# A change to a kernel

A Trainium2 kernel in Tile for eight cores. Each change is traced through the code before it is run; then its result is given, and at the end why.

## The inputs

From the reference program:

~~~python
kernel_name = 'mk_xattn_ffn_d1_seqx_r8_068f8f'
~~~

The reference program's inputs, by name, type and shape, before any split over the cores:

~~~text
x: bfloat16 [8, 128, 512]
ctx_4096: bfloat16 [8, 128, 512]
L0_xattn_Wq: bfloat16 [512, 4096]
L0_xattn_Wk: bfloat16 [512, 512]
L0_xattn_Wv: bfloat16 [512, 512]
L0_xattn_Wo: bfloat16 [4096, 512]
L0_ffn_w_gate: bfloat16 [1376, 512]
L0_ffn_w_up: bfloat16 [1376, 512]
L0_ffn_w_down: bfloat16 [512, 1376]
~~~

## The kernel

This version passes the check below.

~~~python
from concourse import mybir
from concourse.libnrt import PhysicalAddress
from concourse.masks import make_identity
from concourse.replica_groups import get_dma_mask_from_physical, logical_to_physical_core_id
F32 = mybir.dt.float32
BF16 = mybir.dt.bfloat16
U16 = mybir.dt.uint16
I32 = mybir.dt.int32
I16 = mybir.dt.int16
ALU = mybir.AluOpType
ACTF = mybir.ActivationFunctionType
AX = mybir.AxisListType
H = 512
I_ALL = 1376
IS = I_ALL // 8
NCH = 11
ISP = IS + 4
IW = NCH * 128
WGU = 4 * 2 * ISP
WDC = NCH * 64
QMAX = 65535.0
MAGIC = 12582912.0
EPS = 1e-5
ATT_SCALE = 1.0 / (128.0 ** 0.5)
def input_shard_spec():
    ax = ("core_a", "core_b", "hbm")
    return {
        "x": (ax, None, None),
        "ctx_4096": (ax, None, None),
        "L0_ffn_w_gate": (ax, None),
        "L0_ffn_w_up": (ax, None),
        "L0_ffn_w_down": (ax, None),
    }
def kernel(tc, ins, outs):
    nc = tc.nc
    groups = [list(range(8))]
    out = outs[0]
    with (
        tc.sbuf_pool(name="const", bufs=1) as cst,
        tc.sbuf_pool(name="big", bufs=1) as big,
    ):
        wsend = big.tile([128, WGU], BF16, name="wsend")
        wdsend = big.tile([128, WDC], BF16, name="wdsend")
        wall = big.tile([128, 8, WGU], BF16, name="wall")
        wdall = big.tile([128, 8, WDC], BF16, name="wdall")
        rx = [big.tile([n, 9, 1], F32, name=f"rx{i}") for i, n in enumerate((2, 2, 6))]
        osend = [big.tile([128, H // 2], BF16, name=f"osend{i}") for i in range(2)]
        oall = [big.tile([128, 7, H // 2], BF16, name=f"oall{i}") for i in range(2)]
        xt = big.tile([128, H], BF16, name="xt")
        ct = big.tile([128, H], BF16, name="ct")
        wk = big.tile([128, 4, 512], BF16, name="wk")
        wv = big.tile([128, 4, 512], BF16, name="wv")
        wq = [big.tile([128, 4, 1024], BF16, name=f"wq{g}") for g in range(4)]
        wo = [big.tile([128, 8, 512], BF16, name=f"wo{g}") for g in range(4)]
        wgu_n = big.tile([128, 3, 512], BF16, name="wgu_n")
        wd_n = big.tile([128, 704], BF16, name="wd_n")
        wz = big.tile([128, 256], BF16, name="wz")
        nc.vector.memset(wz[:], 0.0)
        nc.vector.memset(wgu_n[:, 2, :], 0.0)
        kview = ins["L0_xattn_Wk"][:, :].rearrange("(c p) n -> p c n", p=128)
        vview = ins["L0_xattn_Wv"][:, :].rearrange("(c p) n -> p c n", p=128)
        qview = ins["L0_xattn_Wq"][:, :].rearrange("(c p) n -> p c n", p=128)
        oview = ins["L0_xattn_Wo"][:, :].rearrange("(h p) n -> p h n", p=128)
        wg_d, wu_d, wd_d = ins["L0_ffn_w_gate"], ins["L0_ffn_w_up"], ins["L0_ffn_w_down"]
        nc.sync.dma_start(out=xt[:], in_=ins["x"][0])
        nc.scalar.dma_start(out=ct[:], in_=ins["ctx_4096"][0])
        nc.sync.dma_start(out=wk[:, :, 0:256], in_=kview[:, :, 0:256])
        nc.scalar.dma_start(out=wk[:, :, 256:512], in_=kview[:, :, 256:512])
        nc.sync.dma_start(out=wq[0][:, :, 0:512], in_=qview[:, :, 0:512])
        nc.sync.dma_start(out=wv[:], in_=vview)
        nc.sync.dma_start(out=wgu_n[:, 0, :], in_=wg_d[0:128, :])
        nc.sync.dma_start(out=wq[0][:, :, 512:1024], in_=qview[:, :, 512:1024])
        nc.sync.dma_start(out=wgu_n[:, 1, :], in_=wu_d[0:128, :])
        for g in range(3):
            for lo in (0, 512):
                nc.sync.dma_start(out=wq[g + 1][:, :, lo:lo + 512],
                                  in_=qview[:, :, (g + 1) * 1024 + lo:(g + 1) * 1024 + lo + 512])
            if g == 0:
                nc.sync.dma_start(out=wgu_n[0:44, 2, :], in_=wg_d[128:IS, :])
                nc.sync.dma_start(out=wgu_n[64:108, 2, :], in_=wu_d[128:IS, :])
            if g == 1:
                nc.sync.dma_start(out=wd_n[0:64, :], in_=wd_d[:, 0:704])
                nc.sync.dma_start(out=wd_n[64:128, :], in_=wd_d[:, I_ALL - 704:I_ALL])
            nc.sync.dma_start(out=wo[g][:], in_=oview[:, g * 8:g * 8 + 8, :])
        nc.sync.dma_start(out=wo[3][:], in_=oview[:, 24:32, :])
        identb = cst.tile([128, 128], BF16, name="identb")
        identf = cst.tile([128, 128], F32, name="identf")
        mask2 = cst.tile([2, 3], F32, name="mask2")
        mask6 = cst.tile([6, 6], F32, name="mask6")
        nhalf = cst.tile([128, 1], F32, name="nhalf")
        make_identity(nc, identb[:])
        make_identity(nc, identf[:])
        nc.gpsimd.memset(nhalf[:], -0.5)
        for r in rx:
            nc.vector.memset(r[:, 8, :], 0.0)
        def ln_stats(src, tag):
            st6 = cst.tile([128, 6], F32, name=f"st6{tag}")
            mv = cst.tile([128, 2], F32, name=f"mv{tag}")
            rstd = cst.tile([128, 1], F32, name=f"rstd{tag}")
            nc.vector.bn_stats(st6[:], src)
            nc.vector.bn_aggr(mv[:], st6[:])
            ve = cst.tile([128, 1], F32, name=f"ve{tag}")
            nc.vector.tensor_scalar(ve[:], mv[:, 1:2], EPS, None, ALU.add)
            nc.gpsimd.tensor_tensor(rstd[:], ve[:], nhalf[:], ALU.pow)
            return mv, rstd
        with tc.manual_schedule(), tc.collective(
            replica_groups=groups,
            sems=11,
            shared_outs=[wall[:], wdall[:], *(r[:, 0:8, :] for r in rx), *(o[:] for o in oall)],
        ) as cc:
            sem_w, sem_d, *sem_x = cc.sems
            sem_o = sem_x[3:9]
            with (
                tc.sbuf_pool(name="att", bufs=2) as att,
                tc.psum_pool(name="pacc", bufs=1) as pacc,
                tc.psum_pool(name="ptr", bufs=2) as ptr,
                tc.psum_pool(name="pmm", bufs=2) as pmm,
                tc.psum_pool(name="psc", bufs=2) as psc,
            ):
                hsT = big.tile([128, 4, 256], BF16, name="hsT")
                def warm_a(n):
                    wp = psc.tile([128, 2, 256], F32, name="ss")
                    for _ in range(n):
                        nc.tensor.matmul(wp[:, 0, :], lhsT=wz[:, 0:128], rhs=wz[:], start=True, stop=True)
                kT = big.tile([128, 4, 256], BF16, name="kT")
                vt = big.tile([128, 2, 512], BF16, name="vt")
                kps = [pmm.tile([128, 512], F32, name="mm") for _ in range(2)]
                def k_proj(t, heads):
                    for kvh in heads:
                        for c in range(4):
                            nc.tensor.matmul(
                                kps[t][:, kvh * 128:(kvh + 1) * 128],
                                lhsT=wk[:, c, kvh * 128:(kvh + 1) * 128],
                                rhs=hsT[:, c, t * 128:(t + 1) * 128], start=c == 0, stop=c == 3)
                warm_a(11)
                tps = ptr.tile([128, 8, 128], BF16, name="tps")
                for c in range(4):
                    nc.tensor.transpose(tps[:, c, :], ct[:, c * 128:(c + 1) * 128], identb[:])
                mv, rstd = ln_stats(xt[:], "a")
                nc.scalar.copy(hsT[:, :, 0:128], tps[:, 0:4, :])
                warm_a(3)
                xn = big.tile([128, H], BF16, name="xn")
                nc.vector.tensor_scalar(xn[:], xt[:], mv[:, 0:1], rstd[:], ALU.subtract, ALU.mult)
                k_proj(0, (0,))
                tps = ptr.tile([128, 8, 128], BF16, name="tps")
                for c in range(4):
                    nc.tensor.transpose(tps[:, c, :], xn[:, c * 128:(c + 1) * 128], identb[:])
                k_proj(0, (1, 2, 3))
                nc.vector.tensor_copy(hsT[:, :, 128:256], tps[:, 0:4, :])
                nc.scalar.copy(kT[:, :, 0:128], kps[0][:].rearrange("p (a b) -> p a b", a=4))
                k_proj(1, range(4))
                nc.scalar.copy(kT[:, :, 128:256], kps[1][:].rearrange("p (a b) -> p a b", a=4))
                nc.vector.memset(mask2[:, 0:1], 1.0 / QMAX)
                nc.vector.tensor_copy(mask2[:, 1:2], identf[0:2, 1:2])
                nc.vector.tensor_copy(mask2[:, 2:3], identf[0:2, 0:1])
                idp = identf[0:6, 0:6].rearrange("p (a b) -> p b a", b=2)
                nc.vector.tensor_copy(mask6[:, 3:6], idp[:, 1, :])
                nc.vector.tensor_tensor(mask6[:, 0:3], idp[:, 0, :], idp[:, 1, :], ALU.add)
                nc.vector.tensor_scalar(mask6[:, 0:3], mask6[:, 0:3], 1.0 / QMAX, None, ALU.mult)
                def v_proj(t, cr=range(4)):
                    if cr[0] == 0:
                        vps[t] = pmm.tile([128, 512], F32, name="mm")
                    for c in cr:
                        nc.tensor.matmul(vps[t][:], lhsT=hsT[:, c, t * 128:(t + 1) * 128],
                                         rhs=wv[:, c, :], start=c == 0, stop=c == 3)
                    if cr[-1] == 3:
                        nc.scalar.copy(vt[:, t, :], vps[t][:])
                vps = {}
                acc = [pacc.tile([128, 512], F32, name=f"acc{hf}")[:, 0:256] for hf in range(2)]
                for hf in range(2):
                    nc.tensor.matmul(acc[hf], lhsT=identb[:], rhs=xt[:, hf * 256:hf * 256 + 256],
                                     start=True, stop=False)
                def q_proj(i, defer=False):
                    qT = att.tile([128, 4, 128], BF16, name="qT", bufs=3)
                    g, b = divmod(i, 2)
                    ps = pmm.tile([128, 512], F32, name="mm")
                    p2 = ptr.tile([128, 8, 128], BF16, name="tps")[:].rearrange("p a b -> p (a b)").bitcast(F32) if i == 1 else ps[:]
                    for j in range(4):
                        hh = b * 4 + j
                        dst = p2 if j > 1 else ps[:]
                        for c in range(4):
                            nc.tensor.matmul(
                                dst[:, j * 128:(j + 1) * 128],
                                lhsT=wq[g][:, c, hh * 128:(hh + 1) * 128],
                                rhs=hsT[:, c, 128:256], start=c == 0, stop=c == 3)
                        if i == 1 and j % 2:
                            nc.vector.tensor_scalar(qT[:, j - 1:j + 1, :].rearrange("p a b -> p (a b)"),
                                                    dst[:, j * 128 - 128:j * 128 + 128], ATT_SCALE, None, ALU.mult)
                            if j == 1:
                                quant_am(1, 0, 4)
                    def evac():
                        if i in (2, 7):
                            nc.vector.tensor_scalar(qT[:].rearrange("p a b -> p (a b)"), ps[:], ATT_SCALE, None, ALU.mult)
                        elif i != 1:
                            nc.scalar.activation(qT[:].rearrange("p a b -> p (a b)"), ps[:], ACTF.Copy, scale=ATT_SCALE)
                    if defer:
                        return qT, evac
                    evac()
                    return qT
                def scores(i, qT, mid=None, half=None, ahalf=None):
                    g = i // 2
                    P = att.tile([128, 4, 256], BF16, name="P", bufs=3)
                    nm = att.tile([128, 4], F32, name="nm", bufs=3)
                    rs = att.tile([128, 4], F32, name="rs", bufs=3)
                    ri = att.tile([128, 4], F32, name="ri", bufs=3)
                    Pn = att.tile([128, 4, 256], BF16, name="Pn", bufs=3)
                    sss = []
                    for b in range(2):
                        ss = psc.tile([128, 2, 256], F32, name="ss")
                        sss.append(ss)
                        for j in range(2):
                            nc.tensor.matmul(ss[:, j, :], lhsT=qT[:, b * 2 + j, :], rhs=kT[:, g, :],
                                             start=True, stop=True)
                        nc.vector.tensor_reduce(nm[:, b * 2:b * 2 + 2], ss[:], AX.X, ALU.max, negate=True)
                        if half and b == 0:
                            half()
                    if mid:
                        mid()
                    for b in range(2):
                        if ahalf and b:
                            ahalf()
                        for j in range(2):
                            h = b * 2 + j
                            nc.scalar.activation(P[:, h, :], sss[b][:, j, :], ACTF.Exp,
                                                 bias=nm[:, h:h + 1], accum_out=rs[:, h:h + 1])
                    def fin(dve=(), act=(), parts=range(2), hook=None):
                        for b in parts:
                            nc.vector.reciprocal(ri[:, b * 2:b * 2 + 2], rs[:, b * 2:b * 2 + 2])
                            if hook and b:
                                hook()
                            for j in range(2):
                                h = b * 2 + j
                                if h in act:
                                    nc.scalar.activation(Pn[:, h, :], P[:, h, :], ACTF.Copy, scale=ri[:, h:h + 1])
                                    continue
                                eng = nc.vector if h in dve else nc.gpsimd
                                eng.tensor_scalar(Pn[:, h, :], P[:, h, :], ri[:, h:h + 1], 1.0,
                                                  ALU.mult, ALU.mult)
                        return Pn
                    return fin
                def flat(ap):
                    return ap.rearrange("p a b -> p (a b)")
                def p_tr(Pn, last=False, flip=0):
                    pT = att.tile([128, 2, 512], BF16, name="pT")
                    tps = ptr.tile([128, 8, 128], BF16, name="tps")
                    tp2 = ptr.tile([128, 8, 128], BF16, name="tps") if last else tps
                    for t in range(2):
                        dst = tp2 if t else tps
                        for j in range(4):
                            nc.tensor.transpose(dst[:, t * 4 + j, :], Pn[:, j, t * 128:(t + 1) * 128], identb[:])
                        if last:
                            (nc.scalar.copy if t ^ flip else nc.vector.tensor_copy)(
                                pT[:, t, :], flat(dst[:, t * 4:t * 4 + 4, :]))
                    if not last:
                        nc.vector.tensor_copy(flat(pT[:]), flat(tps[:]))
                    return pT
                def pv(i, pT, split=False, cp=nc.vector.tensor_copy):
                    g = i // 2
                    oT = att.tile([128, 4, 128], BF16, name="oT")
                    ps = pmm.tile([128, 512], F32, name="mm")
                    if not split:
                        for t in range(2):
                            nc.tensor.matmul(ps[:], lhsT=vt[:, t, g * 128:(g + 1) * 128], rhs=pT[:, t, :],
                                             start=t == 0, stop=t == 1)
                        cp(flat(oT[:]), ps[:])
                        return oT
                    ss = psc.tile([128, 2, 256], F32, name="ss")
                    for hf, dst in enumerate((ps[:, 0:256], ss[:, 0, :])):
                        for t in range(2):
                            nc.tensor.matmul(dst, lhsT=vt[:, t, g * 128:(g + 1) * 128],
                                             rhs=pT[:, t, hf * 256:hf * 256 + 256],
                                             start=t == 0, stop=t == 1)
                        (nc.scalar.copy if hf else nc.vector.tensor_copy)(flat(oT[:, 2 * hf:2 * hf + 2, :]), dst)
                    return oT
                def wo_mm(i, oT, heads=range(4)):
                    g, b = divmod(i, 2)
                    order = [(j, hf) for j in heads for hf in range(2)]
                    if i == 7:
                        order = [(j, hf) for hf in range(2) for j in heads]
                    for j, hf in order:
                        nc.tensor.matmul(acc[hf], lhsT=oT[:, j, :],
                                         rhs=wo[g][:, b * 4 + j, hf * 256:hf * 256 + 256],
                                         start=False, stop=i == 7 and j == 3)
                qw = {}
                def quant_1(k, lo, w):
                    src = (wgu_n[:].rearrange("p a b -> p (a b)") if k < 3 else wd_n[:])[:, lo:lo + w]
                    nb = w // 32
                    am = att.tile([128, nb], F32, name=f"am{k}", bufs=1)
                    sc = att.tile([128, nb], F32, name=f"sc{k}", bufs=1)
                    iv = att.tile([128, nb], F32, name=f"iv{k}", bufs=1)
                    qi = att.tile([128, w], I16, name=f"qi{k}", bufs=1)
                    wf = att.tile([128, w if k < 3 else 848], BF16, name=f"wf{k}", bufs=1)
                    if k == 3:
                        nc.gpsimd.memset(wf[:, 704:848], 0.0)
                        qw["d"] = wf
                        wf = wf[:, 0:704]
                    s3 = src.rearrange("p (n b) -> p n b", b=32)
                    qw[k] = (s3, sc, iv, qi, wf, nb, am)
                def quant_am(k, lo, hi):
                    s3, am = qw[k][0], qw[k][6]
                    nc.vector.tensor_reduce(am[:, lo:hi], s3[:, lo:hi, :], AX.X, ALU.max, apply_absolute_value=True)
                def quant_1b(k):
                    s3, sc, iv, qi, wf, nb, am = qw[k]
                    nc.vector.tensor_scalar(sc[:], am[:], 1.0 / 7.0, 1e-12, ALU.mult, ALU.max)
                def quant_1c(k):
                    s3, sc, iv, qi, wf, nb, am = qw[k]
                    nc.vector.reciprocal(iv[:], sc[:])
                def quant_2(k, eng):
                    s3, sc, iv, qi, wf, nb, _ = qw[k]
                    eng.tensor_tensor(qi[:].rearrange("p (n b) -> p n b", b=32), s3,
                                      iv[:].unsqueeze(2).broadcast_to([128, nb, 32]), ALU.mult)
                def quant_3(k, eng=nc.vector):
                    s3, sc, iv, qi, wf, nb, _ = qw[k]
                    eng.tensor_scalar(qi[:], qi[:], -8.0, 7.0, ALU.max, ALU.min)
                    nc.gpsimd.tensor_tensor(wf[:].rearrange("p (n b) -> p n b", b=32),
                                            qi[:].rearrange("p (n b) -> p n b", b=32),
                                            sc[:].unsqueeze(2).broadcast_to([128, nb, 32]), ALU.mult)
                d4 = wsend[:].rearrange("p (j c u k) -> p c u k j", j=16, c=4, u=2)
                wdp = att.tile([128, 12, 64], BF16, name="wdp", bufs=1)
                def wd_perm(eng):
                    wv4 = wdp[:].rearrange("p k (r j) -> p r k j", j=16)
                    for k0, nk in ((0, 10), (10, 2)):
                        src = qw["d"][:, 16 * k0:16 * k0 + 4 * IS].rearrange("p (r f) -> p r f", f=IS)
                        eng(wv4[:, :, k0:k0 + nk, :],
                            src[:, :, 0:nk * 16].rearrange("p r (k j) -> p r k j", j=16))
                def quant_b(k):
                    wf = qw[k][4]
                    tps = ptr.tile([128, 8, 128], BF16, name="tps")
                    if k < 3:
                        for c in range(4):
                            nc.tensor.transpose(tps[:, c, :], wf[:, c * 128:(c + 1) * 128], identb[:])
                        if k < 2:
                            nc.scalar.copy(d4[:, :, k, 0:8, :],
                                           tps[:, 0:4, :].rearrange("p c (k j) -> p c k j", j=16))
                        else:
                            for u in range(2):
                                nc.scalar.copy(d4[:, :, u, 8:11, :], tps[:, 0:4, u * 64:u * 64 + 48].rearrange(
                                    "p c (k j) -> p c k j", j=16))
                        return
                    tps2 = ptr.tile([128, 8, 128], BF16, name="tps")
                    wdf = wdp[:].rearrange("p k f -> p (k f)")
                    for k in range(NCH):
                        nc.tensor.transpose((tps2 if k > 7 else tps)[:, k % 8, :], wdf[:, k * 64:k * 64 + 128],
                                            identb[:])
                    return tps, tps2
                def wd_evac(tt):
                    d3 = wdsend[:].rearrange("p (k f) -> p k f", k=NCH)
                    for tp, k0, nk in ((tt[0], 0, 8), (tt[1], 8, 3)):
                        for lo in (0, 64):
                            nc.scalar.copy(d3[lo:lo + 64, k0:k0 + nk, :], tp[lo:lo + 64, 0:nk, lo:lo + 64])
                qTs, fin, Pn, oT = {}, {}, {}, None
                qTs[0] = q_proj(0)
                v_proj(0)
                quant_1(0, 0, 512)
                quant_am(0, 0, 16)
                quant_1b(0)
                quant_1c(0)
                quant_2(0, nc.gpsimd)
                quant_3(0, nc.gpsimd)
                fin[0] = scores(0, qTs[0])
                v_proj(1, range(2))
                quant_1(1, 512, 512)
                qTs[1] = q_proj(1)
                quant_am(1, 4, 16)
                v_proj(1, range(2, 4))
                Pn[0] = fin[0](act=(1, 3), dve=(0, 2), hook=lambda: quant_1b(1))
                def q_half():
                    quant_1c(1)
                    quant_2(1, nc.gpsimd)
                def q2():
                    qTs[2] = q_proj(2)
                fin[1] = scores(1, qTs[1], q2, q_half)
                for i in range(4):
                    if i == 0:
                        fin[1](parts=(0,))
                    pT = p_tr(Pn[i])
                    if i == 2:
                        quant_b(1)
                        quant_1(3, 0, 704)
                        quant_am(3, 0, 22)
                        quant_1b(3)
                    if i == 1:
                        quant_1(2, 1024, 512)
                        quant_am(2, 0, 16)
                        quant_1b(2)
                        quant_1c(2)
                    if i == 0:
                        Pn[1] = fin[1](parts=(1,), act=(3,), dve=(2,))
                        qTs[3], q3_evac = q_proj(3, True)
                    else:
                        Pn[i + 1] = fin[i + 1](act=(3,))
                        if i == 1:
                            quant_2(2, nc.gpsimd)
                        if i == 2:
                            quant_3(2)
                            quant_1c(3)
                        if i == 3:
                            quant_3(3)
                    if i == 1:
                        quant_b(0)
                    if oT is not None:
                        wo_mm(i - 1, oT)
                    if i == 3:
                        quant_b(2)
                        inc_g = cc.remote_dma_broadcast_einops(wall[:], wsend[:], remote_sem=sem_w,
                                                               repeat="R p f -> S p R f")
                    if i == 0:
                        def mid0():
                            qTs["o"] = pv(0, pT, cp=nc.scalar.copy)
                            q3_evac()
                        fin[2] = scores(2, qTs[2], mid0)
                        oT = qTs["o"]
                        quant_3(1)
                    else:
                        if i == 1:
                            late = []
                            oT = pv(i, pT, cp=lambda *a: late.append(a))
                        if i == 1:
                            def mid1():
                                qTs[4], qTs["e"] = q_proj(4, True)
                            fin[3] = scores(3, qTs[3], mid1, None, lambda: qTs["e"]())
                        else:
                            def half2():
                                qTs["o"] = pv(i, pT)
                            def mid2():
                                qTs[i + 3], qTs["e"] = q_proj(i + 3, True)
                            fin[i + 2] = scores(i + 2, qTs[i + 2], mid2, half2, lambda: qTs["e"]())
                            oT = qTs["o"]
                        if i == 1:
                            nc.vector.tensor_copy(*late[0])
                    if i == 2:
                        quant_2(3, nc.gpsimd)
                pT = p_tr(Pn[4])
                Pn[5] = fin[5]()
                wo_mm(3, oT)
                fin[6] = scores(6, qTs[6])
                oT = pv(4, pT)
                qTs[7] = q_proj(7)
                pT = p_tr(Pn[5], True)
                Pn[6] = fin[6](act=(1, 3))
                wo_mm(4, oT, range(2))
                fin[7] = scores(7, qTs[7])
                oT5 = pv(5, pT)
                pT = p_tr(Pn[6])
                wo_mm(4, oT, range(2, 4))
                wo_mm(5, oT5, range(2))
                Pn[7] = fin[7](dve=(1, 3), act=(2,))
                wd_perm(nc.gpsimd.tensor_copy)
                oT = pv(6, pT, True)
                wo_mm(5, oT5, range(2, 4))
                pT = p_tr(Pn[7], True, 1)
                wo_mm(6, oT, range(2))
                oT7 = pv(7, pT, True)
                wo_mm(6, oT, range(2, 4))
                wo_mm(7, oT7)
                wd_ps = quant_b(3)
                cc.wait_inc(sem_w, inc_g, acquire=[wall[:]])
                x1 = big.tile([128, H], F32, name="x1")
                xh = big.tile([128, H], BF16, name="xh")
                xj = [big.tile([128, H], BF16, name=f"xj{k}") for k in range(2)]
                st62 = cst.tile([128, 2, 6], F32, name="st62")
                mv = cst.tile([128, 2], F32, name="mvb")
                rstd = cst.tile([128, 1], F32, name="rstdb")
                ve = cst.tile([128, 1], F32, name="veb")
                rm = cst.tile([128, 2], F32, name="rm")
                hsl = [slice(0, 256), slice(256, 512)]
                for hf in range(2):
                    nc.vector.bn_stats(st62[:, hf, :], acc[hf])
                    nc.scalar.copy(xh[:, hsl[hf]], acc[hf])
                nc.vector.bn_aggr(mv[:], st62[:])
                nc.vector.tensor_scalar(ve[:], mv[:, 1:2], EPS, None, ALU.add)
                nc.gpsimd.tensor_tensor(rstd[:], ve[:], nhalf[:], ALU.pow)
                for k, sign in enumerate((1.0, -1.0)):
                    nc.vector.tensor_scalar(xj[k][:], xh[:], sign, -3.0e38, ALU.mult, ALU.max,
                                            accum_out=rm[:, k:k + 1])
                for hf in range(2):
                    nc.scalar.copy(x1[:, hsl[hf]], acc[hf])
                wd_evac(wd_ps)
                st0 = cst.tile([128, 2], F32, name="st0")
                nc.vector.tensor_scalar(st0[:, 0:1], rm[:, 0:1], mv[:, 0:1], rstd[:], ALU.subtract, ALU.mult)
                nc.vector.tensor_scalar(st0[:, 1:2], rm[:, 1:2], mv[:, 0:1], rstd[:], ALU.add, ALU.mult)
                hn = big.tile([128, H], F32, name="hn")
                wm = pmm.tile([128, 512], F32, name="mm")
                for _ in range(5):
                    nc.tensor.matmul(wm[:], lhsT=identb[:], rhs=wv[:, 0, :], start=True, stop=True)
            with (
                tc.sbuf_pool(name="ffn", bufs=1) as ffn,
                tc.psum_pool(name="pgu", bufs=1, reuse_waits="tile") as pgu,
            ):
                ub = [pgu.tile([128, 512], F32, name=f"ub{r}") for r in range(4)]
                gb = [pgu.tile([128, 512], F32, name=f"gb{r}") for r in range(4)]
                wscr = [3]
                def warm(n, w=512):
                    for _ in range(n):
                        nc.tensor.matmul(ub[wscr[0]][:, 0:w], lhsT=identb[:], rhs=wv[:, 0, 0:w], start=True, stop=True)
                def small(n, tag):
                    return ffn.tile([128, n], F32, name=tag)
                class Exch:
                    def __init__(self, k, n):
                        self.k, self.n = k, n
                        i = (2, 0, 2)[k]
                        self.w = 3 if n == 2 else 6
                        self.pt = gb[i][0:n, 384:512]
                        self.pb = gb[i + 1][:, 384 + 8 * k:384 + 8 * k + self.w]
                    def transpose(self, st):
                        nc.tensor.transpose(self.pt, st, identf[:])
                    def send(self):
                        k, n = self.k, self.n
                        loc = ffn.tile([n, 1], F32, name=f"loc{k}")
                        nc.vector.tensor_reduce(loc[:], self.pt, AX.X, ALU.max)
                        inc = cc.remote_dma_broadcast_einops(rx[k][:, 0:8, :], loc[:], remote_sem=sem_x[k],
                                                             repeat="R p f -> S p R f")
                        cc.wait_inc(sem_x[k], inc, acquire=[rx[k][:, 0:8, :]])
                    def gather(self):
                        k, n = self.k, self.n
                        gm = ffn.tile([n, 1], F32, name=f"gm{k}")
                        nc.vector.tensor_reduce(gm[:], rx[k][:].rearrange("p a b -> p (a b)"), AX.X, ALU.max)
                        nc.tensor.matmul(self.pb, lhsT=gm[:].broadcast_to([n, 128]),
                                         rhs=mask2[:] if n == 2 else mask6[:], start=True, stop=True)
                    def params(self, floor, sign=None, neg=False):
                        k = self.k
                        rec, inv, zp = small(1, f"rec{k}"), small(1, f"inv{k}"), small(1, f"zp{k}")
                        zq = ffn.tile([128, 1], U16, name=f"zq{k}")
                        nc.vector.reciprocal(rec[:], self.pb[:, 0:1])
                        nc.vector.scalar_tensor_tensor(zq[:], rec[:], floor, self.pb[:, 1:2], ALU.min, ALU.mult)
                        if sign is None:
                            nc.vector.tensor_scalar(inv[:], rec[:], floor, None, ALU.min)
                        else:
                            nc.vector.tensor_scalar(inv[:], rec[:], floor, sign, ALU.min, ALU.mult)
                        nc.vector.tensor_copy(zp[:], zq[:])
                        if neg:
                            nzp = small(1, f"nzp{k}")
                            nc.vector.tensor_scalar(nzp[:], zq[:], -1.0, None, ALU.mult)
                            return inv, zp, nzp
                        return inv, zp
                dmy = ffn.tile([128, 1], F32, name="dmy")
                nc.scalar.activation(dmy[:], st0[:, 0:1], ACTF.Silu)
                e0 = Exch(0, 2)
                e0.transpose(st0[:])
                e0.send()
                inc_d = cc.remote_dma_broadcast_einops(wdall[:], wdsend[:], remote_sem=sem_d,
                                                       repeat="R p f -> S p R f")
                cc.wait_inc(sem_d, inc_d, acquire=[wdall[:]])
                for o in oall:
                    nc.gpsimd.memset(o[:], 0.0)
                nc.vector.tensor_scalar(hn[:], x1[:], mv[:, 0:1], rstd[:], ALU.subtract, ALU.mult)
                warm(4)
                def hn_tr(c):
                    nc.tensor.transpose(ub[c // 2][:, c % 2 * 128:c % 2 * 128 + 128],
                                        hn[:, c * 128:(c + 1) * 128], identf[:])
                hn_tr(0)
                e0.gather()
                for c in range(1, 4):
                    hn_tr(c)
                warm(3)
                inv0, zp0 = e0.params(1e12)
                hq = ffn.tile([128, 4, 128], U16, name="hq")
                hT = ffn.tile([128, 4, 128], BF16, name="hT")
                nc.vector.tensor_scalar(flat(hq[:, 0:2, :]), ub[0][:, 0:256], inv0[:], zp0[:], ALU.mult, ALU.add)
                nc.scalar.activation(flat(hq[:, 2:4, :]), ub[1][:, 0:256], ACTF.Identity, bias=zp0[:], scale=inv0[:])
                for c in (0, 2):
                    nc.vector.tensor_scalar(flat(hT[:, c:c + 2, :]), flat(hq[:, c:c + 2, :]), zp0[:], None, ALU.subtract)
                s0, hsh, rs0 = small(1, "s0"), small(1, "hsh"), small(1, "rs0")
                FM = small(3, "FM")
                nc.vector.tensor_scalar(s0[:], e0.pb[:, 0:1], 1e-12, None, ALU.max)
                nc.vector.tensor_scalar(hsh[:], s0[:], 0.5, None, ALU.mult)
                nc.vector.reciprocal(rs0[:], s0[:])
                nc.vector.memset(FM[:, 1:2], 1e-12)
                nc.vector.tensor_scalar(FM[:, 0:1], rs0[:], 1e-12, None, ALU.mult)
                nc.vector.tensor_scalar(FM[:, 2:3], rs0[:], 1e-12, None, ALU.mult)
                def wide(dt, tag):
                    return ffn.tile([128, IW], dt, name=tag)
                rg, r2 = small(8, "rg"), small(24, "r2")
                rgv = rg[:].rearrange("p (a b) -> p a b", a=2)
                r2v = r2[:].rearrange("p (a b) -> p a b", a=6)
                nc.gpsimd.memset(r2[:], 0.0)
                ob = wide(BF16, "ob")
                st1, st2 = small(2, "st1"), small(6, "st2")
                th, dg, uf, pp = (wide(F32, t) for t in ("th", "dg", "uf", "pp"))
                gs, ue, pr, po, ju, jv = (wide(BF16, t) for t in ("gs", "ue", "pr", "po", "ju", "jv"))
                qg, qu, sq, q2 = (wide(U16, t) for t in ("qg", "qu", "sq", "q2"))
                oi = wide(I32, "oi")
                bs = [slice(0, 384), slice(384, 768), slice(768, 1152), slice(1152, IW)]
                bw = [384, 384, 384, 256]
                c01 = slice(0, 768)
                cs = bs
                wallf = wall[:].rearrange("p r f -> p (r f)")
                wst = 8 * NCH
                def gu_lhs(k, up, c):
                    q = (2 * c + up) * NCH + k
                    return wallf[:, q:q + 127 * wst + 1:wst]
                def gu_mm(bank, j, up):
                    for k in range(3 * j, min(3 * j + 3, NCH)):
                        o = k % 3 * 128
                        for c in range(4):
                            nc.tensor.matmul(bank[:, o:o + 128], lhsT=gu_lhs(k, up, c), rhs=hT[:, c, :],
                                             start=c == 0, stop=c == 3)
                def fold(junk, src, sl, sign, dst):
                    nc.vector.tensor_scalar(junk[:, sl], src[:, sl], sign, 0.0, ALU.mult, ALU.max, accum_out=dst)
                def g_copy(j):
                    nc.scalar.copy(gs[:, cs[j]], gb[j][:, 0:bw[j]])
                def g_stats(j):
                    fold(ju, gs, cs[j], 1.0, rgv[:, 0, j:j + 1])
                    fold(jv, gs, cs[j], -1.0, rgv[:, 1, j:j + 1])
                def raw_p(j):
                    nc.scalar.activation(pr[:, cs[j]], gb[j][:, 0:bw[j]], ACTF.Silu, scale=s0[:])
                def u_copy(j):
                    nc.scalar.copy(ue[:, cs[j]], ub[j][:, 0:bw[j]])
                def raw_o(j):
                    nc.gpsimd.tensor_tensor(po[:, cs[j]], pr[:, cs[j]], ue[:, cs[j]], ALU.mult)
                for j in range(4):
                    gu_mm(gb[j], j, 0)
                gu_mm(ub[0], 0, 1)
                gu_mm(ub[1], 1, 1)
                def p_fold(j):
                    fold(ju, pr, cs[j], -1.0, r2v[:, 3, j:j + 1])
                def u_fold(j, neg, sl=None):
                    fold(jv if neg else ju, ue, sl or cs[j], -1.0 if neg else 1.0, r2v[:, neg, j:j + 1])
                def o_fold(j, neg, sl):
                    fold(jv if neg else ju, po, sl, -1.0 if neg else 1.0, r2v[:, 4 + neg, j:j + 1])
                g_copy(0)
                raw_p(0)
                for j in (1, 2, 3):
                    g_copy(j)
                raw_p(1)
                raw_p(2)
                u_copy(0)
                u_copy(1)
                raw_p(3)
                g_stats(0)
                p_fold(0)
                for j in (1, 2, 3):
                    g_stats(j)
                nc.vector.tensor_reduce(st1[:], rgv, AX.X, ALU.max)
                p_fold(1)
                e1 = Exch(1, 2)
                e1.transpose(st1[:])
                gu_mm(ub[2], 2, 1)
                gu_mm(ub[3], 3, 1)
                u_copy(2)
                nc.scalar.activation(r2v[:, 2, 0:1], st1[:, 0:1], ACTF.Silu, scale=s0[:])
                u_copy(3)
                nc.scalar.activation(dg[:, 0:1], s0[:], ACTF.Tanh)
                raw_o(0)
                e1.send()
                p_fold(2)
                sg, ig, zp1, nzp1, hs, hbias = (small(1, t) for t in ("sg", "ig", "zp1", "nzp1", "hs", "hbias"))
                zq1 = ffn.tile([128, 1], U16, name="zq1")
                raw_o(1)
                raw_o(2)
                u_fold(0, 0, c01)
                u_fold(0, 1, c01)
                p_fold(3)
                e1.gather()
                warm(7)
                u_fold(2, 0)
                u_fold(2, 1)
                nc.vector.tensor_tensor(sg[:], e1.pb[:, 0:1], FM[:, 0:1], ALU.max)
                nc.gpsimd.tensor_tensor(hs[:], sg[:], hsh[:], ALU.mult)
                raw_o(3)
                u_fold(3, 0)
                nc.vector.reciprocal(ig[:], sg[:])
                u_fold(3, 1)
                nc.vector.tensor_tensor(zq1[:], e1.pb[:, 1:2], ig[:], ALU.mult)
                o_fold(0, 0, cs[0])
                nc.vector.tensor_copy(zp1[:], zq1[:])
                nc.gpsimd.tensor_scalar(nzp1[:], zp1[:], -1.0, None, ALU.mult)
                nc.gpsimd.tensor_tensor(hbias[:], nzp1[:], hs[:], ALU.mult)
                def q_gate(j, eng):
                    if eng is nc.scalar:
                        eng.activation(qg[:, bs[j]], gs[:, bs[j]], ACTF.Identity, bias=zp1[:], scale=ig[:])
                    else:
                        eng.tensor_scalar(qg[:, bs[j]], gs[:, bs[j]], ig[:], zp1[:], ALU.mult, ALU.add)
                def sig(j):
                    nc.scalar.activation(th[:, bs[j]], qg[:, bs[j]], ACTF.Tanh, bias=hbias[:], scale=hs[:])
                def sig_q(j, eng):
                    eng.tensor_scalar(sq[:, bs[j]], th[:, bs[j]], 32768.0, 32768.0, ALU.mult, ALU.add)
                def silu(j):
                    nc.vector.scalar_tensor_tensor(pp[:, bs[j]], qg[:, bs[j]], zp1[:], sq[:, bs[j]],
                                                   ALU.subtract, ALU.mult)
                def dgt(j):
                    nc.scalar.activation(dg[:, bs[j]], qg[:, bs[j]], ACTF.Identity, bias=nzp1[:])
                def pp_pool(j):
                    nc.gpsimd.tensor_tensor(pp[:, bs[j]], dg[:, bs[j]], sq[:, bs[j]], ALU.mult)
                for j in (1, 2):
                    q_gate(j, nc.gpsimd)
                q_gate(0, nc.scalar)
                for j in range(3):
                    sig(j)
                dgt(2)
                sig_q(0, nc.gpsimd)
                o_fold(0, 1, cs[0])
                for neg in range(2):
                    o_fold(1, neg, slice(384, IW))
                nc.vector.tensor_reduce(st2[:], r2v, AX.X, ALU.max)
                q_gate(3, nc.vector)
                sig(3)
                dgt(3)
                e2 = Exch(2, 6)
                e2.transpose(st2[:])
                e2.send()
                sig_q(1, nc.vector)
                silu(0)
                sig_q(2, nc.gpsimd)
                pp_pool(2)
                sig_q(3, nc.gpsimd)
                e2.gather()
                silu(1)
                SI, INV, ZP, NZP = (small(3, t) for t in ("SI", "INV", "ZP", "NZP"))
                ZQ = ffn.tile([128, 3], U16, name="ZQ")
                invp, inv3, hi3 = small(1, "invp"), small(1, "inv3"), small(1, "hi3")
                nc.vector.tensor_tensor(SI[:], e2.pb[:, 0:3], FM[:], ALU.max)
                nc.vector.reciprocal(INV[:], SI[:])
                nc.vector.tensor_tensor(ZQ[:], e2.pb[:, 3:6], INV[:], ALU.mult)
                nc.vector.scalar_tensor_tensor(invp[:], INV[:, 1:2], 2.0 / 65536.0, hs[:], ALU.mult, ALU.mult)
                nc.vector.tensor_copy(ZP[:], ZQ[:])
                pp_pool(3)
                nc.vector.tensor_scalar(NZP[:], ZQ[:], -1.0, None, ALU.mult)
                nc.vector.scalar_tensor_tensor(inv3[:], INV[:, 2:3], SI[:, 1:2], SI[:, 0:1], ALU.mult, ALU.mult)
                invu, zpu, nzpu, zpp, nzp3 = INV[:, 0:1], ZP[:, 0:1], NZP[:, 0:1], ZP[:, 1:2], NZP[:, 2:3]
                for sl in (bs[0], slice(384, 1152), bs[3]):
                    nc.scalar.activation(q2[:, sl], pp[:, sl], ACTF.Identity, bias=zpp, scale=invp[:])
                nc.scalar.activation(dg[:, bs[3]], q2[:, bs[3]], ACTF.Identity, bias=NZP[:, 1:2])
                nc.vector.tensor_scalar(qu[:, bs[0]], ue[:, bs[0]], invu, zpu, ALU.mult, ALU.add)
                nc.vector.tensor_scalar(qu[:, 384:], ue[:, 384:], invu, zpu, ALU.mult, ALU.add)
                nc.vector.tensor_scalar(uf[:, bs[0]], qu[:, bs[0]], nzpu, inv3[:], ALU.add, ALU.mult)
                nc.vector.tensor_scalar(hi3[:], NZP[:, 2:3], QMAX, None, ALU.add)
                for j in (1, 2, 3):
                    nc.gpsimd.tensor_scalar(uf[:, bs[j]], qu[:, bs[j]], nzpu, inv3[:], ALU.add, ALU.mult)
                nc.gpsimd.tensor_tensor(th[:, bs[3]], dg[:, bs[3]], uf[:, bs[3]], ALU.mult)
                nc.gpsimd.tensor_scalar(sq[:, bs[3]], th[:, bs[3]], ZP[:, 2:3], 1.0, ALU.add, ALU.mult)
                nc.tensor.matmul(ub[wscr[0]][0:1, 0:1], lhsT=ZP[:, 0:1], rhs=NZP[:, 0:1], start=True, stop=True)
                warm(7)
                dn = [ub[0][:, 0:256], ub[1][:, 0:256]]
                def down(hf, c):
                    nc.tensor.matmul(dn[hf].rearrange("p (a b) -> p a b", a=4), lhsT=ob[:, c * 128:(c + 1) * 128],
                                     rhs=wdall[:, 4 * hf:4 * hf + 4, c * 64:(c + 1) * 64],
                                     start=c == 0, stop=c == NCH - 1)
                def downs(hf, j):
                    for c in range(*chunks[j]):
                        down(hf, c)
                chunks = [(0, 3), (3, 6), (6, 9), (9, 11)]
                def o_mul(j):
                    nc.vector.scalar_tensor_tensor(oi[:, bs[j]], q2[:, bs[j]], zpp, uf[:, bs[j]],
                                                   ALU.subtract, ALU.mult)
                def o_clip(j, eng):
                    eng.tensor_scalar(ob[:, bs[j]], oi[:, bs[j]], hi3[:], nzp3, ALU.min, ALU.max)
                q3 = ffn.tile([128, 384], U16, name="q3")
                o_mul(0)
                o_mul(1)
                nc.scalar.activation(q3[:], oi[:, bs[1]], ACTF.Identity, bias=ZP[:, 2:3])
                o_clip(0, nc.vector)
                o_mul(2)
                nc.scalar.activation(ob[:, bs[1]], q3[:], ACTF.Identity, bias=nzp3)
                o_clip(2, nc.vector)
                nc.vector.tensor_scalar(ob[:, bs[3]], sq[:, bs[3]], nzp3, None, ALU.add)
                s3 = small(1, "s3")
                for j in range(4):
                    downs(0, j)
                for j in range(4):
                    downs(1, j)
                nc.vector.tensor_scalar(s3[:], SI[:, 2:3], s0[:], None, ALU.mult)
                for hf in range(2):
                    sl = slice(hf * 256, hf * 256 + 256)
                    nc.vector.scalar_tensor_tensor(osend[hf][:], dn[hf], s3[:], x1[:, sl], ALU.mult, ALU.add)
                pieces = [(0, range(1, 3)), (0, range(4, 7)), (0, range(3, 8, 4)),
                          (1, range(1, 3)), (1, range(3, 7)), (1, range(7, 8))]
                ov = out[:, :, :].rearrange("r p f -> p r f")
                for arm in tc.SwitchCoreId([mybir.EngineType.Pool, mybir.EngineType.SP, mybir.EngineType.Activation], n=128):
                    rank = arm.logical % 8
                    cores = [logical_to_physical_core_id(arm.logical - rank + r, arm.node_id_4) for r in range(8)]
                    root = PhysicalAddress.from_phys(cores[0], node_id=arm.node_id_4)
                    masks = [get_dma_mask_from_physical(c, cores[0]) for c in cores]
                    if rank:
                        for k, (hf, rs) in enumerate(pieces):
                            if rank not in rs:
                                continue
                            if rank % 4 == 3:
                                nc.gpsimd.tensor_copy(osend[hf][:, 0:16], osend[hf][:, 0:16])
                            cc.remote_dma(oall[hf][:, rank - 1, :], osend[hf][:], remote_sem=sem_o[k],
                                          pid=root.pnc, routing_id=root.rid, dma_engine_mask=masks[rank])
                    else:
                        nc.scalar.dma_start(out=out[0][:, 0:256], in_=osend[0][:])
                        nc.gpsimd.dma_start(out=out[0][:, 256:512], in_=osend[1][:])
                        for k, (hf, rs) in enumerate(pieces):
                            src = oall[hf][:, rs[0] - 1:rs[-1]:rs.step, :]
                            cc.wait_inc(sem_o[k], sum(masks[r].bit_count() for r in rs), acquire=[src])
                            eng = nc.scalar if k % 2 else nc.sync
                            eng.dma_start(out=ov[:, rs[0]:rs[-1] + 1:rs.step, hf * 256:hf * 256 + 256], in_=src)
~~~

## The check

Each version is built for the chip and then run in the instruction-level simulator with its race detector on. The run must end, and the outputs must be finite and agree with the reference within bounds. A version can fail by a data race, a semaphore race, a deadlock, NaN or inf, wrong values, a read of memory that it has not written, or a refusal by the build. The simulator fills memory that was never written with NaN and refuses most reads of bytes that still belong to an earlier tile. Tile gives a tile its slot at its first write; tiles of one tag take their slots in the order in which the code first writes them, while other ready work may be reordered; a deadlock over slots is found when the kernel is built. The race detector takes semaphore waits and drains, with what follows from them, as order. Queue order serves between TensorE's matmuls and transposes, except in the row-tile case below; on another engine it does not order a compute instruction's write after an earlier compute instruction's read, whatever the distance. It also counts as data races, when nothing orders them, two engines on one PSUM bank and 32-partition quadrant, reads included; two matmuls from different row tiles of one tiling mode into one bank and quadrant; and two Pool instructions in which different Q7 cores both read or both write the same 16 partitions, the cores being counted from each operand's start partition. A wait on an engine's compute instruction covers its earlier compute instructions. Most reads of SBUF or PSUM bytes last written under another tensor's name are refused, padding included.

## Change 1, to the kernel above

~~~diff
--- before.py
+++ after.py
@@ -589,8 +589,8 @@
                 def gu_lhs(k, up, c):
                     q = (2 * c + up) * NCH + k
                     return wallf[:, q:q + 127 * wst + 1:wst]
-                def gu_mm(bank, j, up):
-                    for k in range(3 * j, min(3 * j + 3, NCH)):
+                def gu_mm(bank, j, up, ks=None):
+                    for k in ks or range(3 * j, min(3 * j + 3, NCH)):
                         o = k % 3 * 128
                         for c in range(4):
                             nc.tensor.matmul(bank[:, o:o + 128], lhsT=gu_lhs(k, up, c), rhs=hT[:, c, :],
@@ -611,7 +611,7 @@
                 for j in range(4):
                     gu_mm(gb[j], j, 0)
                 gu_mm(ub[0], 0, 1)
-                gu_mm(ub[1], 1, 1)
+                gu_mm(ub[1], 1, 1, range(3, 5))
                 def p_fold(j):
                     fold(ju, pr, cs[j], -1.0, r2v[:, 3, j:j + 1])
                 def u_fold(j, neg, sl=None):
@@ -635,6 +635,7 @@
                 p_fold(1)
                 e1 = Exch(1, 2)
                 e1.transpose(st1[:])
+                gu_mm(ub[1], 1, 1, range(5, 6))
                 gu_mm(ub[2], 2, 1)
                 gu_mm(ub[3], 3, 1)
                 u_copy(2)
~~~

### Trace

1. Hunks, in order.
 - `gu_mm` gains `ks=None` and loops `for k in ks or range(3 * j, min(3 * j + 3, NCH))`. Column offset stays `k % 3 * 128`.
 - The early call becomes `gu_mm(ub[1], 1, 1, range(3, 5))`. It touches PSUM tile `ub[1]`, `wallf` and `hT`.
 - After `e1.transpose(st1[:])` a new call `gu_mm(ub[1], 1, 1, range(5, 6))` is added, on the same tile, ahead of the `ub[2]` and `ub[3]` groups. No semaphore, pool tag or shape changes.

2. The loop. Does `ks or range(...)` choose correctly? A non-empty range is truthy, so `range(3, 5)` gives k = 3, 4 and `range(5, 6)` gives k = 5. Calls without `ks` get None and the old range: j = 0 gives 0..2, j = 2 gives 6..8, j = 3 gives 9, 10. The set of products over the kernel is unchanged.

3. Columns per trip on `ub[1]`.
 - k = 3: o = 0, columns 0:128.
 - k = 4: o = 128, columns 128:256.
 - k = 5: o = 256, columns 256:384, now only in the late call.
 The left operand for k = 5, up = 1, c = 0 has q = 11 + 5 = 16. For c = 3 it has q = 77 + 5 = 82, below the 88 chunks, so it stays in bounds as before.

4. Accumulation bits. The late k = 5 group opens with `start=c == 0`. The Trainium skill's PSUM page says that such a matmul clears the written bits over the whole bank and quadrants, not the data. Groups k = 3 and 4 have each run c = 0..3 to the end by then, so nothing of theirs is still accumulating. Sums at 0:256 survive.

5. Readers of `ub[1]` between the two calls. The Act-side lines run `raw_p(1)`, `raw_p(2)`, `u_copy(0)`, `u_copy(1)`, `raw_p(3)`. These stand after the early call and before `st1` is reduced and `e1.transpose(st1[:])` is issued. `u_copy(1)` is `nc.scalar.copy(ue[:, cs[j]], ub[j][:, 0:bw[j]])` with `bw[1]` = 384. It reads columns 0:384 of `ub[1]`. Columns 256:384 have no k = 5 write ahead of that line.

6. Could a dependency make `u_copy(1)` wait for the late k = 5 matmuls? The block is under `tc.manual_schedule()`, and dependencies follow the traced order: the read is recorded first and the late write after it. The edge that results is write after read, so the matmuls wait for the copy. It could not be turned round: with the copy traced ahead of the late group, the copy goes first. That edge also means no race or PSUM collision between the two.

7. Did anything else write `ub[1]` columns 256:384 under this tile's name before the copy?
 - `hn_tr(c)` writes `ub[c // 2]` at `c % 2 * 128`: c = 2 and 3 fill columns 0:128 and 128:256 of `ub[1]`. Not 256:384.
 - `warm` writes `ub[wscr[0]]`, and `wscr = [3]`, so `ub[3]` only.
 - `Exch` with k = 0 uses `gb[2]` and `gb[3]`; with k = 1 it uses `gb[0]` and `gb[1]`.
 - `dn` reuses `ub[1][:, 0:256]`, much later.
 No writer remains for 256:384.

8. What do those bytes hold? The pool `pgu` takes 4 + 4 tiles of one bank each, all 8 banks, which `pacc`, `ptr`, `pmm` and `psc` held before. Columns 256:384 of the bank therefore either carry an earlier tile's data (a `mm`, `ss` or `tps` bank) or were never written (the `acc` tiles use only 0:256). Which bank `ub[1]` gets is not needed: either kind of read is refused.

9. Remaining places. `u_fold(0, 0, c01)` covers columns 0:768 of `ue`, and `raw_o(1)` reads `ue[:, 384:768]`; both would take the bad third of `ue` at 640:768. The late k = 5 result is never copied, since no second `u_copy(1)` exists, and `dn` later overwrites part of the bank. Wrong `ue` values would follow if the read were let through, but the read comes first. The added matmuls sit between the transpose into `gb[0]` and the `ub[2]` groups in queue order on TensorE, with no new wait that could close a cycle.

10. Weighing. The deciding fault is the Act copy of `ub[1][:, 256:384]` ahead of its only writer. It happens on every schedule and on every core, and precedes any wrong-value or NaN effect downstream. Forecast: the simulator refuses that read as memory not written by this tile.

Verdict before the run: it reads memory that it has not written, or goes out of bounds (chance of passing: 3 in 100).

### Result

The version read memory that it had not written, or went out of bounds.

~~~text
concourse.bass_interp.WorkerFailure: Worker process crashed during simulation: 1 (exit code 1), 2 (exit code 1), 3 (exit code 1), 4 (exit code 1), 5 (exit code 1), 6 (exit code 1), 7 (exit code 1), 8 (exit code 1)
Worker 1 raised RuntimeError: Attempt to read data for psum tensor ub1_958 (id: 63) accessed memory that's partially uninitialized
(The other workers' errors are in this exception's `raised`, and on stderr.)
~~~

## Trying a fix

Steps 5, 7 and 8 found it: the message's `ub1_958` (id 63), read in worker 1, is `ub[1]`, whose columns 256:384 `u_copy(1)` reads before the late k = 5 group writes them. The repair must put that copy after the group; one moved line suffices.

~~~diff
--- before.py
+++ after.py
@@ -626,5 +626,4 @@
                 raw_p(2)
                 u_copy(0)
-                u_copy(1)
                 raw_p(3)
                 g_stats(0)
@@ -637,4 +636,5 @@
                 e1.transpose(st1[:])
                 gu_mm(ub[1], 1, 1, range(5, 6))
+                u_copy(1)
                 gu_mm(ub[2], 2, 1)
                 gu_mm(ub[3], 3, 1)
~~~

All 384 columns of `ub[1]` are now written before its only copy, which precedes `raw_o(1)` and `u_fold(0, 0, c01)`. The Act queue now waits for TensorE behind `e1.transpose`, but `st1` needs only earlier `g_copy` results, so no cycle closes. Tile orders the copy against the bank's writes, `dn` included, and no tile or count is added. A hidden race over the changed order is the small remaining risk. Chance of passing: 94 in 100.

The patched version was refused by the build.

~~~text
(TensorTensor: I-309)Source Kernel "test_kernel:timed_kernel"File "kernel.py",line 310 [ERROR] [NCC_EBIR028] Integer TensorTensor operation mult requires matching dtypes for all operands, got in0=bfloat16 in1=float32 out=int16 - All operands of an integer TensorTensor operation on Pool must have the same dtype. Shift operations are the exception where in1 (shift amount) must be uint32.
~~~

### A second try, on top of the first

The uninitialised read of `ub1_958` is no longer reported, so the run does not refute the first cause; the build now refuses another instruction, outside change 1. The message names a Pool TensorTensor `mult` with in0 bfloat16, in1 float32 and out int16, at line 310. Only `quant_2` has those types: `s3` is BF16, `iv` F32 and `qi` I16, and all four calls pass `nc.gpsimd`. That the unchanged kernel passed does not remove this refusal, whose rule, as the message puts it, binds Pool. A repair can take the mixed product off Pool. VectorE computes in FP32 and needs no new tile. Two more Pool products mix an integer with floats: the last one of `quant_3` (I16, F32, BF16) and `pp_pool` (F32, U16, F32). They likely fall under the same rule, so they move too.

~~~diff
--- before.py
+++ after.py
@@ -308,10 +308,10 @@
                 def quant_2(k, eng):
                     s3, sc, iv, qi, wf, nb, _ = qw[k]
-                    eng.tensor_tensor(qi[:].rearrange("p (n b) -> p n b", b=32), s3,
+                    nc.vector.tensor_tensor(qi[:].rearrange("p (n b) -> p n b", b=32), s3,
                                       iv[:].unsqueeze(2).broadcast_to([128, nb, 32]), ALU.mult)
                 def quant_3(k, eng=nc.vector):
                     s3, sc, iv, qi, wf, nb, _ = qw[k]
                     eng.tensor_scalar(qi[:], qi[:], -8.0, 7.0, ALU.max, ALU.min)
-                    nc.gpsimd.tensor_tensor(wf[:].rearrange("p (n b) -> p n b", b=32),
+                    nc.vector.tensor_tensor(wf[:].rearrange("p (n b) -> p n b", b=32),
                                             qi[:].rearrange("p (n b) -> p n b", b=32),
                                             sc[:].unsqueeze(2).broadcast_to([128, nb, 32]), ALU.mult)
@@ -683,5 +683,5 @@
                     nc.scalar.activation(dg[:, bs[j]], qg[:, bs[j]], ACTF.Identity, bias=nzp1[:])
                 def pp_pool(j):
-                    nc.gpsimd.tensor_tensor(pp[:, bs[j]], dg[:, bs[j]], sq[:, bs[j]], ALU.mult)
+                    nc.vector.tensor_tensor(pp[:, bs[j]], dg[:, bs[j]], sq[:, bs[j]], ALU.mult)
                 for j in (1, 2):
                     q_gate(j, nc.gpsimd)
~~~

No Pool TensorTensor with an integer operand remains, and the copy of `ub[1]` stays behind its writer. Every producer still precedes its reader in the code, so the moved products add no cycle, and no tile changes size. The risks are a different rounding into `qi` on VectorE, a further build rule on Pool's integer `tensor_scalar` lines, or a refusal that does not depend on the types alone. These are moderate. Chance of passing: 77 in 100.

The patched version passed the check.

The pass confirms that no read of `ub[1]` precedes its writer and that the build accepts the kernel with the three products on VectorE; the patched version was not run on a chip. The moved copy cures the read, and `u_copy(1)` gives up its place before the `e1` transpose. The products give up Pool's share of that work. The moves in `quant_3` and `pp_pool` are not shown to be needed, since no run tried the kernel without them and with `quant_2` moved.

## Why change 1 failed

The deciding rule, that most reads of unwritten bytes are refused, comes from the check. Before the change, the full three-chunk `gu_mm(ub[1], 1, 1)` ahead of `u_copy(1)` protected the copy.

A chip would not refuse. By the Trainium skill's PSUM page, data persists from earlier use, so `ue[:, 640:768]` would take stale values, which feed `raw_o(1)`, the folds and `qu`. That is harm; not run on a chip.

The second rule comes from the build's message: operands of an integer TensorTensor on Pool share one dtype, shifts excepted. Change 1 touches no such line, and the kernel that passes at the top holds the same `quant_2`. The runs do not show why the refusal appeared only in the first try. They also do not show whether the rule reaches a product with a float output, as in `quant_3` and `pp_pool`.

The trace in hindsight. Steps 5 and 7 decided it, and both hold. The numbers in steps 3 and 9 hold when recounted: offset 256 for k = 5, q from 16 to 82, and the bad third of `ue` at 640:768.

Step 8 left open whether the bank held an earlier tile's data or nothing; the message says uninitialized, and does not say which bank was used. Step 9 notes that the late result is never copied; in the patched version `u_copy(1)` follows the late call and copies it. Step 6 argued the dependency direction from code order, and the result agrees with it.

The trace did not look at the dtypes of the Pool products, which the change leaves alone. The build's refusal of one of them could not be forecast from the hunks.

To carry over. When a group of matmuls that fills one PSUM tile is split and part is moved later, list each reader of the tile between the two places and compare its column range with what has been written so far.
